# A change to a kernel

A Trainium2 kernel in raw Bass. Each change is traced through the code before it is run; then its result is given, and at the end why.

## The inputs

From the reference program:

~~~python
kernel_name = 'mk_seq_postln_d1_jaxref_r8_22b9d2'
_drawn_inputs = setup_inputs
def setup_inputs(seed: int=0):
    np.random.seed(seed)
    _w = jnp.asarray
    def _L0_attn_setup():
        import jax, jax.numpy as jnp
        import numpy as np
        B, S, E, H = (8, 128, 128, 16)
        EPS = 0.001
        key = jax.random.key(seed)
        ks = jax.random.split(key, 5)
        x = jax.random.normal(ks[0], (B, S, E), dtype=jnp.float32)
        Wq = jax.random.normal(ks[1], (E, E), dtype=jnp.float32) * 0.02
        Wk = jax.random.normal(ks[2], (E, E), dtype=jnp.float32) * 0.02
        Wv = jax.random.normal(ks[3], (E, E), dtype=jnp.float32) * 0.02
        rel_table = jax.random.normal(ks[4], (2 * S - 1, H), dtype=jnp.float32) * 0.02
        gamma = jnp.ones((E,), dtype=jnp.float32)
        beta = jnp.zeros((E,), dtype=jnp.float32)
        return {'x': x, 'Wq': Wq, 'Wk': Wk, 'Wv': Wv, 'rel_table': rel_table, 'gamma': gamma, 'beta': beta}
    _L0_attn_in = _L0_attn_setup()
    def _L0_ffn_setup():
        import jax, jax.numpy as jnp
        import numpy as np
        TOP_K = 4
        key = jax.random.key(seed)
        ks = jax.random.split(key, 5)
        B, T, D = (2, 128, 128)
        P, PD = (32, 32)
        return {'x': jax.random.normal(ks[0], (B, T, D), dtype=jnp.float32), 'hasher_w': jax.random.normal(ks[1], (PD, D), dtype=jnp.float32) * 0.03, 'keys': jax.random.normal(ks[2], (P, PD), dtype=jnp.float32) * 0.1, 'values_down': jax.random.normal(ks[3], (P, D, PD), dtype=jnp.float32) * 0.01, 'values_up': jax.random.normal(ks[4], (P, PD, D), dtype=jnp.float32) * 0.01, 'scale': jnp.full((1,), 0.1, dtype=jnp.float32)}
    _L0_ffn_in = _L0_ffn_setup()
    _d = {'L0_attn_x': _L0_attn_in['x'], 'L0_attn_Wq': _L0_attn_in['Wq'], 'L0_attn_Wk': _L0_attn_in['Wk'], 'L0_attn_Wv': _L0_attn_in['Wv'], 'L0_attn_rel_table': _L0_attn_in['rel_table'], 'L0_attn_gamma': _L0_attn_in['gamma'], 'L0_attn_beta': _L0_attn_in['beta'], 'L0_ffn_hasher_w': _L0_ffn_in['hasher_w'], 'L0_ffn_keys': _L0_ffn_in['keys'], 'L0_ffn_values_down': _L0_ffn_in['values_down'], 'L0_ffn_values_up': _L0_ffn_in['values_up'], 'L0_ffn_scale': _L0_ffn_in['scale']}
    _x0 = _d['L0_attn_x']
    _d['L0_attn_x'] = jax.random.normal(jax.random.fold_in(jax.random.key(seed), 1), (4, 512, 128), dtype=_x0.dtype)
    del _x0
    return _d
def setup_inputs(seed=0):
    import zlib
    import numpy as np
    out = dict(_drawn_inputs(seed))
    spreads = {'L0_attn_gamma': (1.0, 0.2), 'L0_attn_beta': (0.0, 0.1)}
    factors = {'L0_attn_Wq': 8.0,
     'L0_attn_Wk': 8.0,
     'L0_ffn_hasher_w': 42.005,
     'L0_ffn_keys': 41.407,
     'L0_ffn_values_down': 44.173,
     'L0_ffn_values_up': 40.714}
    for name, (base, spread) in spreads.items():
        noise = np.random.default_rng([zlib.crc32(name.encode()), seed]).standard_normal(out[name].shape)
        drawn = base * np.exp(spread * noise) if base else spread * noise
        out[name] = jnp.asarray(drawn.astype(out[name].dtype))
    for name, factor in factors.items():
        out[name] = (out[name] * factor).astype(out[name].dtype)
    return out
~~~

## The kernel

This version passes the check below. Parts that the changes do not touch are left out, as marked.

~~~python
import concourse.bass as bass
from concourse import mybir
from contextlib import ExitStack
def bass_postln_attention_product_key_ffn(nc, x, w_q, w_k, w_v, rel_table, gamma, beta,
                                          hasher_w, keys, values_down, values_up, ffn_scale, out):
    F32, BF16 = mybir.dt.float32, mybir.dt.bfloat16
    ALU, ACT, AX = mybir.AluOpType, mybir.ActivationFunctionType, mybir.AxisListType
    B, S, E = x.shape
    H = rel_table.shape[1]
    D = E // H
    P = 128
    C = S // P
    J = 4
# ... lines 14 to 20 left out
    PARTS = 3
# ... lines 22 to 24 left out
    LEAD = 7
    EARLY = (LEAD - 1) * C
# ... lines 27 to 39 left out
    with ctx:
# ... lines 41 to 54 left out
        scale_sb, half_scale = sb("scale_sb", [P, 1]), sb("half_scale", [P, 1])
# ... lines 56 to 58 left out
        parts = sb("parts", [P, B, 2, PARTS, S], BF16)
        resid = sb("resid", [P, 2, 2, S])
# ... lines 61 to 94 left out
        si_ps = pb("si_ps", [P, S])
# ... lines 96 to 100 left out
        rows_loaded, beta_loaded = sem("rows_loaded"), sem("beta_loaded")
# ... lines 102 to 104 left out
        x_turned, xt_copied, qk_made, v_made = sem("x_turned"), sem("xt_copied"), sem("qk_made"), sem("v_made")
        high_made, resid_made, v_copied = sem("high_made"), sem("resid_made"), sem("v_copied")
        first_mid, first_split, mid_made, low_made = sem("first_mid"), sem("first_split"), sem("mid_made"), sem("low_made")
        last_copied, last_resid = sem("last_copied"), sem("last_resid")
# ... lines 109 to 112 left out
        table_mm, table_copied = sem("table_mm"), sem("table_copied")
# ... lines 114 to 130 left out
        def maxima_of(t, u, more):
            if t == 0 and u < C:
                return [divmod(k, C) for k in range(EARLY + u * (C + 1), EARLY + (u + 1) * (C + 1))]
# ... lines 134 to 204 left out
        POOL_STEPS = ["bias", "aeps", "acentre", "apow", "ascale", "gamma", "resid", "beps", "bcentre", "bpow",
# ... lines 206 to 223 left out
        def qk_bank(b, a):
            return [(st_ps[:, 1, :], st_ps[:, 2, :]), (mi_ps[:, :], si_ps[:, :])][b % 2][a]
# ... lines 226 to 231 left out
        def split_count(b, a):
            return 2 * (b - 1) + a + 1
# ... lines 234 to 237 left out
        def rounds(engine, round_):
            for t, kind in enumerate(KINDS[:-1]):
# ... lines 240 to 244 left out
        def _(sp):
            def load_slice(t, g):
# ... lines 247 to 249 left out
                for a, stack in enumerate((q_stack, k_stack)):
# ... lines 251 to 272 left out
            def write_parts(b, heads, written):
                for i in range(PARTS):
                    for a in range(2):
                        if b:
                            sp.wait_ge(low_made, split_count(b, a))
                        else:
                            sp.wait_ge(*((high_made, a + 1), (first_mid, a + 1), (first_split, a + 1))[i])
                        rows = parts_dram[b, a, :, heads].rearrange("(i d) h s -> i h d s" if a == 0 else
                                                                   "(d i) h s -> i h d s", i=PARTS)
                        sp.dma_start(rows[i], parts[heads.start * D:heads.stop * D, b, a, i]).then_inc(written, 16)
# ... lines 283 to 293 left out
            sp.dma_start(gamma_sb[:], bass.AP(gamma.tensor, 0, [[0, P], [1, E]])).then_inc(rows_loaded, 16)
            sp.dma_start(scale_sb[:], bass.AP(ffn_scale.tensor, 0, [[0, P], [1, 1]])).then_inc(rows_loaded, 16)
# ... lines 296 to 333 left out
        def _(pool):
            def split_shift(t, g):
                n, m = t * G + g, neg_max[:, g % 2, :]
                pool.wait_ge(max_ready, n * (J * C) + J * C)
                if not (is0(t) and g == 0):
                    pool.wait_ge(misc_ready, shift_job(t, g - 1, is_misc) if g else shift_job(t - 1, G - 1, is_misc))
                    apart(pool)
                nc.gpsimd.tensor_copy(shift_parts[:, 0, :], m).then_inc(shift_chain, 1)
                pool.wait_ge(shift_chain, n * 3 + 1)
                nc.gpsimd.tensor_sub(shift_res[:], m, shift_parts[:, 0, :]).then_inc(shift_chain, 1)
                pool.wait_ge(shift_chain, n * 3 + 2)
                apart(pool)
                nc.gpsimd.tensor_copy(shift_parts[:, 1, :], shift_res[:]).then_inc(shift_chain, 1)
                pool.wait_ge(shift_chain, n * 3 + 3)
                nc.gpsimd.tensor_sub(shift_parts[:, 2, :], shift_res[:], shift_parts[:, 1, :]).then_inc(shift_split, 1)
            def fetch_values(t, g):
                if not is0(t):
                    pool.wait_ge(pv_done, (t - 1) * U + C * (g + 1))
                    apart(pool)
                first = HALF_TILE * (g % 2)
                nc.gpsimd.tensor_copy(v_cur[:, :, g * J:(g + 1) * J, first:first + D],
                                      v_all[:, :, g * J:(g + 1) * J, t, :]).then_inc(v_ready, 1)
            def norm(f, k, eps, dst, src, centre=True):
                made, done = (late_step, late_pool) if k == "c" else (dve_step, pool_step)
                m, v, scale = (late_mv, late_veps, late_rstd) if k == "c" else (mv, veps, rstd)
                pool.wait_ge(made, dve_at(f, k + "mv"))
                apart(pool)
                nc.gpsimd.tensor_scalar(v[:], m[:, :, 1], eps, None, ALU.add).then_inc(done, 1)
                if centre:
                    nc.gpsimd.tensor_tensor(dst, src, m[:, :, 0:1].to_broadcast([P, C, E]), ALU.subtract) \
                        .then_inc(done, 1)
                pool.wait_ge(done, pool_at(f, k + "eps"))
                nc.gpsimd.tensor_tensor(scale[:], v[:], minus_half[:], ALU.pow).then_inc(done, 1)
                if centre:
                    pool.wait_ge(done, pool_at(f, k + "pow"))
                    return nc.gpsimd.tensor_tensor(dst, dst, scale[:].unsqueeze(2).to_broadcast([P, C, E]), ALU.mult)
            def weigh(f, t, j):
                pool.wait_ge(hidden_made, hidden_count(f, j))
                if t < B:
                    pool.wait_ge(side_done, job(t, f"w{j}", is_side))
                else:
                    pool.wait_ge(tail_copied, TAIL_POOL.index(j) + 1)
                nc.gpsimd.tensor_tensor(hid[:, j], hid[:, j], w_rows[:, j], ALU.mult).then_inc(weighed, 1)
            def split_weights(f):
                pool.wait_ge(dve_step, dve_at(f, "w"))
                if f:
                    pool.wait_ge(side_ready, job(f, "wt", is_side))
                    apart(pool)
                nc.gpsimd.tensor_copy(w_parts[:, :, 0, :], w_tok[:]).then_inc(w_chain, 1)
                pool.wait_ge(w_chain, f * 3 + 1)
                nc.gpsimd.tensor_sub(w_res[:], w_tok[:], w_parts[:, :, 0, :]).then_inc(w_chain, 1)
                pool.wait_ge(w_chain, f * 3 + 2)
                nc.gpsimd.tensor_copy(w_parts[:, :, 1, :], w_res[:]).then_inc(w_chain, 1)
                pool.wait_ge(w_chain, f * 3 + 3)
                nc.gpsimd.tensor_sub(w_parts[:, :, 2, :], w_res[:], w_parts[:, :, 1, :]).then_inc(w_split, 1)
            def low_parts(b):
                for a in range(2):
                    pool.wait_ge(mid_made, split_count(b, a))
                    nc.gpsimd.tensor_sub(parts[:, b, a, 2, :], resid[:, b % 2, a], parts[:, b, a, 1, :]) \
                        .then_inc(low_made, 1)
            nc.gpsimd.memset(ident[:], 0.0).then_inc(consts_made, 1)
            pool.wait_ge(consts_made, 1)
            nc.gpsimd.affine_select(out=ident[:], in_=ident[:], compare_op=ALU.not_equal, fill=1.0, base=0,
                                    pattern=[[-1, P]], channel_multiplier=1).then_inc(consts_made, 1)
            two_ones = 1.0019378662109375
            pool.wait_ge(consts_made, 2)
            nc.gpsimd.memset(k_stack[64:P].bitcast(F32), two_ones).then_inc(stack_set, 1)
            pool.wait_ge(stack_set, 1)
            nc.gpsimd.memset(v_cur[:], 0.0).then_inc(consts_made, 1)
            nc.gpsimd.memset(minus_half[:], -0.5).then_inc(consts_made, 1)
            nc.gpsimd.memset(sim[:, :, NE:], FILLER)
            nc.gpsimd.memset(taken[:, :, TOPK:], FILLER).then_inc(consts_made, 1)
            nc.gpsimd.memset(shift_parts[:], 0.0).then_inc(consts_made, 1)
            pool.wait_ge(consts_made, 6)
            nc.gpsimd.tensor_copy(ident_bf[:], ident[:]).then_inc(consts_made, 1)
            for half in range(2):
                sums = v_cur[:].rearrange("p c (n k j) w -> p c n k j w", n=PAIRS, k=2)[:, :, :, half]
                last = HALF_TILE * half + D
                for n in range(PAIRS):
                    i = nc.gpsimd.memset(sums[:, :, n, :, last:last + 1], 1.0)
            i.then_inc(consts_made, 1)
            def add_beta(b):
                pool.wait_ge(x_turned, b + 1)
                nc.gpsimd.tensor_tensor(x_sb[:, b], x_sb[:, b], beta_sb[:].unsqueeze(1).to_broadcast([P, C, E]),
                                        ALU.add).then_inc(xb_ready, 1)
            pool.wait_ge(beta_loaded, 16)
            add_beta(0)
            add_beta(1)
            low_parts(1)
            low_parts(2)
# ... lines 424 to 435 stand in the diff
                if i:
                    pool.wait_ge(spread_made, i)
# ... lines 438 to 443 stand in the diff
                    fetch_values(t, G - 1)
                if experts and attention:
                    pool.wait_ge(misc_done, job(t, f"o{PAIRS - 1}", is_kept))
                    nc.gpsimd.tensor_tensor(z[:].rearrange("p c (h d) -> p c h d", d=D),
                                            attn[:].rearrange("p c (h d) -> p c h d", d=D),
                                            bias_v[:, :, :, f, :], ALU.add).then_inc(pool_step, 1)
                if attention:
                    split_shift(t, 1)
                if is0(t):
                    low_parts(B - 1)
                if experts:
                    norm(f, "a", EPS_ATTENTION, z[:], z[:]).then_inc(pool_step, 1)
                    pool.wait_ge(pool_step, pool_at(f, "ascale"))
                    nc.gpsimd.tensor_tensor(z[:], z[:], gamma_sb[:].unsqueeze(1).to_broadcast([P, C, E]),
                                            ALU.mult).then_inc(pool_step, 1)
                    pool.wait_ge(pool_step, pool_at(f, "gamma"))
                    nc.gpsimd.tensor_tensor(z[:], z[:], x_sb[:, f], ALU.add).then_inc(pool_step, 1)
                    norm(f, "b", EPS_LN, x1[:, f % 2], z[:]).then_inc(pool_step, 1)
                if attention:
                    split_shift(t, 2)
                    if more:
                        fetch_values(t + 1, 0)
                if experts:
                    pool.wait_ge(dve_step, dve_at(f, "top"))
                    nc.gpsimd.tensor_tensor(sdiff[:], sim[:, :, 0:NE], top[:, :, 0:1].to_broadcast([P, C, NE]),
                                            ALU.subtract).then_inc(pool_step, 1)
                if attention:
                    if more:
                        fetch_values(t + 1, 1)
                    split_shift(t, 3)
                if experts:
                    split_weights(f)
                    for j in range(SHIFT_AFTER):
                        weigh(f, t, j)
                if attention:
                    if more:
                        split_shift(t + 1, 0)
                        fetch_values(t + 1, 2)
                    if experts:
                        for j in range(SHIFT_AFTER, FJ):
                            weigh(f, t, j)
                            if late and j == NORM_AFTER:
                                late_norm(t - 2)
            def late_norm(f):
                pool.wait_ge(y_stored, f * 16 + 1)
                norm(f, "c", EPS_LN, y_out[:], y[:]).then_inc(y_made, 1)
            rounds(pool, round_)
            f = B - 1
            norm(f, "a", EPS_ATTENTION, None, None, centre=False)
            norm(f, "b", EPS_LN, None, None, centre=False)
            norm(f - 1, "c", EPS_LN, None, None, centre=False)
            pool.wait_ge(dve_step, dve_at(f, "top"))
            nc.gpsimd.tensor_tensor(sdiff[:], sim[:, :, 0:NE], top[:, :, 0:1].to_broadcast([P, C, NE]),
                                    ALU.subtract).then_inc(pool_step, 1)
            split_weights(f)
            for j in TAIL_POOL:
                weigh(f, B, j)
            norm(f, "c", EPS_LN, None, None, centre=False)
            pool.wait_ge(late_pool, pool_at(f, "cpow"))
            pool.wait_ge(y_stored, f * 16 + 1)
            for c in SECOND_HALF:
                i = nc.gpsimd.tensor_scalar(y_out[:, c, :], y[:, c, :], late_mv[:, c, 0:1], late_rstd[:, c:c + 1],
                                            ALU.subtract, ALU.mult)
            i.then_inc(half_made, 1)
        @block.scalar
        def _(act):
            def copy(dst, src, scale=1.0):
                return nc.scalar.activation(dst, src, ACT.Copy, scale=scale)
            def middle_parts(b):
                for a in range(2):
                    act.wait_ge(*((last_resid, 2 - a) if b == B - 1 else (resid_made, 2 * b + a + 1)))
                    copy(parts[:, b, a, 1, :], resid[:, b % 2, a]).then_inc(mid_made if b else first_mid, 1)
            def x_copy(b):
                act.wait_ge(x_turned, b + 1)
                copy(x_t(b), turned_bank(b)).then_inc(xt_copied, 1)
            def high_parts(b):
                for a in range(2):
                    act.wait_ge(qk_made, 2 * b + a + 1)
                    copy(parts[:, b, a, 0, :], qk_bank(b, a)).then_inc(high_made, 1)
            for dst, src, loaded in ((wq_sb, w_q, proj_loaded[0]), (wk_sb, w_k, proj_loaded[1]), (wv_sb, w_v, proj_loaded[2])):
                nc.scalar.dma_start(dst[:], src).then_inc(loaded, 16)
            x_copy(0)
            x_copy(1)
            high_parts(0)
            middle_parts(0)
            x_copy(2)
            x_copy(3)
            high_parts(1)
            middle_parts(1)
            high_parts(2)
            act.wait_ge(table_mm, 1)
            copy(rel_t[:], mi_ps[:, :]).then_inc(table_copied, 1)
            act.wait_ge(table_mm, 2)
            copy(keys_t[:], si_ps[0:PD, 0:NE]).then_inc(table_copied, 1)
            middle_parts(2)
            act.wait_ge(table_mm, 3)
            copy(sim_w[:], si_ps[:, 0:NE]).then_inc(table_copied, 1)
            def bias_copy(g):
                act.wait_ge(bias_mm, g - CG + 2)
                if g >= CG + 2:
                    act.wait_ge(bias_turned, g - CG - 1)
                n = constant_from((g + 1) * J - 1) + 1
                turned = bias_t[:, g % 2, :].rearrange("p (a r) -> p r a", r=H)
                made = bias_banks(g)[0][:, 0:n * HPB].rearrange("p (r a) -> p r a", r=n)
                copy(turned[:, 0:n, :], made)
                copy(turned[:, n:, :], made[:, n - 1:n, :].to_broadcast([P, H - n, HPB])).then_inc(bias_copied, 1)
            def bias_keep(g):
                act.wait_ge(bias_turned, g - CG + 1)
                copy(bias_v[:, :, g * J:(g + 1) * J].rearrange("p c j b d -> p c (j b d)"),
                     bias_banks(g)[1].rearrange("p (c n) -> p c n", c=C)).then_inc(bias_kept, 1)
            def bias_spread():
                act.wait_ge(bias_mm, 1)
                n = CG * J * B * D
                copy(bias_v[:, :, 0:CG * J].rearrange("p c h b d -> p c (h b d)"),
                     st_ps[:, 2, 0:n].unsqueeze(1).to_broadcast([P, C, n])).then_inc(bias_kept, 1)
            def shift_copy(t, g):
                act.wait_ge(misc_ready, shift_job(t, g, is_misc))
                if not (is0(t) and g == 0):
                    act.wait_ge(shift_loaded[(g - 1) % G], 16 * (t if g == 0 else t + 1))
                copy(shift_rows[:, :], mi_bf[0:PARTS * J * C, 0:P]).then_inc(misc_done, 1)
            mi_bf, si_bf = mi_ps[:, :].bitcast(BF16), si_ps[:, :].bitcast(BF16)
            bias_spread()
# ... lines 566 to 581 stand in the diff
                if j == 0 and not (is0(t) and u < 2):
                    act.wait_ge(pv_done, n - 1)
                nc.scalar.activation(probs[:, u % 2, j, :], st_ps[:, score_bank(u * J + j), :], ACT.Exp,
                                     scale=SCORE_SCALE).then_inc(probs_ready, 1)
            def o_copy(t, n, in_round):
                act.wait_ge(pv_done, t * U + 2 * C * (n + 1))
                if not (is0(t) and n == 0):
                    name = f"o{(n - 1) % PAIRS}"
                    act.wait_ge(*((side_ready, job(in_round, name, is_side)) if is_side(name) else
                                  (misc_ready, job(in_round, name, is_misc))))
                copy(o_sb[:], ov_ps[:]).then_inc(o_copied, 1)
            def expert_copy(t, name):
                f = t - 1
                if name == "x1t":
                    act.wait_ge(misc_ready, job(t, name, is_misc))
                    copy(x1_t[:], mi_ps[:]).then_inc(misc_done, 1)
                    return
                if name == "sim":
                    act.wait_ge(misc_ready, job(t, name, is_misc))
                    copy(sim[:, :, 0:NE], mi_ps[:, 0:C * NE].rearrange("p (c n) -> p c n", c=C)).then_inc(misc_done, 1)
                    return
                if name == "wt":
                    act.wait_ge(side_ready, job(t, name, is_side))
                    copy(w_t[:], si_bf[0:PARTS * NE, 0:S]).then_inc(side_done, 1)
                elif name in SPREAD:
                    j = int(name[1:])
                    act.wait_ge(side_ready, job(t, name, is_side))
                    if t > 1:
                        act.wait_ge(weighed, hidden_count(f - 1, j))
                    copy(w_rows[:, j], si_ps[:]).then_inc(side_done, 1)
                else:
                    act.wait_ge(misc_ready, job(t, name, is_misc))
                    j = int(name[4:])
                    nc.scalar.activation(tanh_sb[:, j % 3, :], mi_ps[:], ACT.Tanh, scale=0.5).then_inc(act_step, 1)
            def round_(t, attention, experts, more, late):
                def copies(half):
                    for name in half:
                        if name.startswith("shift") and here(name, attention, experts, more, late):
                            shift_copy(*((t, int(name[5:])) if name != "shift0" else (t + 1, 0)))
                        elif name in ("x1t", "sim", "wt") + SPREAD or name.startswith("down"):
                            if here(name, attention, experts, more, late):
                                expert_copy(t, name)
                for u in range(U):
                    before, behind = jobs_at((attention, experts, more, late), u)
                    if attention:
# ... lines 627 to 635 stand in the diff
                        o_copy(t, 0, t)
                    copies(before)
                    if u == 8 and experts:
                        act.wait_ge(pool_step, pool_at(t - 1, "sdiff"))
                        nc.scalar.activation(sexp[:], sdiff[:], ACT.Exp).then_inc(act_step, 1)
                    if attention:
                        exp(t, u, J - 1)
                    copies(behind)
            rounds(act, round_)
            def tail_gate(j):
                act.wait_ge(tail_down, TAIL_DOWN.index(j) + 1)
                nc.scalar.activation(tail_tanh(j), tail_down_bank(j), ACT.Tanh, scale=0.5).then_inc(act_step, 1)
            act.wait_ge(pv_done, B * U)
            act.wait_ge(side_ready, job(B - 1, "o0", is_side))
            copy(o_sb[:], ov_ps[:]).then_inc(o_copied, 1)
            expert_copy(B, "x1t")
            expert_copy(B, "sim")
            tail_gate(0)
            act.wait_ge(pool_step, pool_at(B - 1, "sdiff"))
            nc.scalar.activation(sexp[:], sdiff[:], ACT.Exp).then_inc(act_step, 1)
            tail_gate(1)
            tail_gate(2)
            tail_gate(3)
            tail_gate(7)
            tail_gate(4)
            tail_gate(5)
            expert_copy(B, "wt")
            tail_gate(6)
            for n, j in enumerate(TAIL_POOL):
                act.wait_ge(tail_spread, j + 1)
                copy(w_rows[:, j], tail_bank(j)).then_inc(tail_copied, 1)
            act.wait_ge(half_made, 1)
            apart(act)
            nc.scalar.dma_start(half_of(out[B - 1], 1), y_out[:, C // 2:]).then_inc(y_stored, 16)
        @block.vector
        def _(dve):
            nc.vector.memset(q_stack[64:P].bitcast(F32), 0.0).then_inc(rows_cleared, 1)
            def resids(b):
                for a in range(2):
                    dve.wait_ge(high_made, 2 * b + a + 1)
                    nc.vector.tensor_sub(resid[:, b % 2, a], qk_bank(b, a), parts[:, b, a, 0, :]).then_inc(resid_made, 1)
            def v_copy(b):
                dve.wait_ge(v_made, b + 1)
                nc.vector.tensor_copy(v_all[:, :, :, b, :].rearrange("p c h d -> p (c h) d"),
                                      v_bank(b).rearrange("p (n d) -> p n d", d=D)).then_inc(v_copied, 1)
            resids(0)
            for a in range(2):
                dve.wait_ge(first_mid, a + 1)
                nc.vector.tensor_sub(parts[:, 0, a, 2, :], resid[:, 0, a], parts[:, 0, a, 1, :]).then_inc(first_split, 1)
            v_copy(0)
            resids(1)
            v_copy(1)
            resids(2)
            v_copy(2)
            v_copy(3)
            def maximum(t, pos, c):
                n, g = t * U + pos, (pos // J) % G
                dve.wait_ge(sm_ready, C * n + c + 1)
                if pos % J == 0 and c == 0 and not (is0(t) and pos // J < 2):
                    dve.wait_ge(shift_split, t * G + pos // J - 1)
                col = (pos % J) * C + c
                nc.vector.tensor_reduce(neg_max[:, g % 2, col:col + 1], sm_ps[:, c % 2, :], AX.X, ALU.max,
                                        negate=True).then_inc(max_ready, 1)
            for k in range(EARLY):
                maximum(0, *divmod(k, C))
            def attend(t, n, in_round):
                name = f"o{n}"
                if is_side(name):
                    dve.wait_ge(side_ready, job(in_round, name, is_side))
                else:
                    dve.wait_ge(misc_ready, job(in_round, name, is_misc))
                bank, done = (si_ps, side_done) if is_side(name) else (mi_ps, misc_done)
                o = bank[:].rearrange("p (c j k w) -> p c j k w", c=C, j=J, k=2)
                nc.vector.reciprocal(rsum[:], o[:, :, :, :, D]).then_inc(rsum_ready, 1)
                dve.wait_ge(rsum_ready, t * PAIRS + n + 1)
                for k in range(2):
                    g = 2 * n + k
                    i = nc.vector.tensor_tensor(attn[:, :, g * J * D:(g + 1) * J * D].rearrange("p c (j d) -> p c j d", d=D),
                                                o[:, :, :, k, 0:D], rsum[:, :, :, k].unsqueeze(3).to_broadcast([P, C, J, D]),
                                                ALU.mult)
# ... lines 716 to 767 left out
            def share(f):
# ... lines 769 to 771 left out
                step(nc.vector.scalar_tensor_tensor(out=w_tok[:], in0=wexp[:], scalar=half_scale[:, 0:1],
                                                    in1=winv[:].unsqueeze(2).to_broadcast([P, C, NE]),
                                                    op0=ALU.mult, op1=ALU.mult))
            def expert_steps(t, u, s, place):
# ... lines 776 to 786 left out
                elif at == place["stats_b"]:
                    dve.wait_ge(pool_step, pool_at(f, "resid"))
# ... lines 789 to 898 left out
            for half, chunks in enumerate((FIRST_HALF, SECOND_HALF)):
# ... lines 900 to 919 left out
        def _(pe):
# ... lines 921 to 927 left out
            def make_qk(b, a):
                pe.wait_ge(xt_copied, b + 1)
                if b >= 2:
                    pe.wait_ge(high_made, 2 * (b - 2) + a + 1)
                    pe.wait_ge(resid_made, 2 * (b - 2) + a + 1)
                nc.tensor.matmul(qk_bank(b, a), (wq_sb, wk_sb)[a][:], x_t(b), start=True, stop=True).then_inc(qk_made, 1)
# ... lines 934 to 941 left out
            def tiled(dst, weights, moving, **flags):
# ... lines 943 to 952 left out
            def maximum_scores(t, pos, c, product=tiled):
# ... lines 954 to 961 left out
            def scores(t, u, j):
# ... lines 963 to 967 left out
                tiled(st_ps[:, score_bank(k), :], k_stack[:, g * J + j, kc * P:(kc + 1) * P],
# ... lines 969 to 989 left out
            def up(f, j, in_round):
# ... lines 991 to 995 left out
                for c in range(C):
                    i = tiled(si_ps[:, c * P:(c + 1) * P], hid[:, j, c * P:(c + 1) * P], up_sb[:, j, :],
# ... lines 998 to 1012 left out
            def misc(t, name, kind):
# ... lines 1014 to 1018 left out
                if is0(t) and name == "shift1":
                    pe.wait_ge(last_copied, 2)
# ... lines 1021 to 1047 left out
                elif name == "sim":
                    pe.wait_ge(misc_done, job(t, "x1t", is_kept))
                    for c in range(C):
                        i = tiled(bank[:, c * NE:(c + 1) * NE], x1_t[:, c * P:(c + 1) * P], sim_w[:],
                                  start=True, stop=True)
                elif name == "wt":
                    pe.wait_ge(w_split, f + 1)
                    pe.wait_ge(spread_made, PARTS)
                    for c in range(C):
                        i = tiled_turn(si_bf[0:PARTS * NE, c * P:(c + 1) * P],
                                       w_parts[:, c].rearrange("p i n -> p (i n)"), ident_bf[:])
                elif name in SPREAD:
                    pe.wait_ge(side_done, job(t, "wt", is_side))
                    i = spread_weights(bank[:, :], int(name[1:]))
                else:
                    j = int(name[4:])
                    if j == 0:
                        pe.wait_ge(experts_loaded, 32)
                    i = tiled(mi_ps[:], down_sb[:, j * NJ:(j + 1) * NJ, :].rearrange("k n d -> k (n d)"), x1_t[:],
                              start=True, stop=True)
                i.then_inc(ready, 1)
            def spread_weights(bank, j, product=tiled):
                return product(bank, spread[:, j].rearrange("r n p -> r (n p)"), w_t[:], start=True, stop=True)
            early = [divmod(k, C) for k in range(EARLY)]
            def early_maxima(n, most=J * C + 2, product=whole):
                for _ in range(n):
                    if early and EARLY - len(early) < most:
                        maximum_scores(0, *early.pop(0), product=product)
            def bias_turn(g):
                pe.wait_ge(bias_copied, g - CG + 1)
                pe.wait_ge(v_copied, B) if g == CG else pe.wait_ge(bias_kept, g - CG + 1)
                for c in range(C):
                    i = turn(bias_banks(g)[1][:, c * P:(c + 1) * P], bias_t[:, g % 2, c * P:(c + 1) * P], ident[:])
                i.then_inc(bias_turned, 1)
            def bias_product(g, kc):
                n = constant_from((g + 1) * J - 1) + 1
                for j in range(J):
                    h = g * J + j
                    window = bass.AP(rel_t, S - 1 - HPB * h + (P // H) * kc, [[pitch, P], [HPB, n], [-1, HPB]])
                    i = nc.tensor.matmul(bias_banks(g)[0][j * TILE:(j + 1) * TILE, 0:n * HPB],
                                         v_all[:, kc, h].rearrange("p b d -> p (b d)"), window,
                                         start=(kc == 0), stop=(kc == C - 1))
                if kc == C - 1:
                    i.then_inc(bias_mm, 1)
            pe.wait_ge(consts_made, 2)
            turn_x(0)
            turn_x(1)
            pe.wait_ge(proj_loaded[0], 16)
            make_qk(0, 0)
            pe.wait_ge(proj_loaded[1], 16)
            make_qk(0, 1)
            turn_x(2)
            turn_x(3)
            pe.wait_ge(proj_loaded[2], 16)
            make_v(0)
            make_qk(1, 0)
            make_qk(1, 1)
            make_v(1)
            make_qk(2, 0)
            make_qk(2, 1)
            make_v(2)
            pe.wait_ge(high_made, 4)
            pe.wait_ge(resid_made, 4)
            pe.wait_ge(rel_loaded, 16)
            for n in range(NWIN // P):
                i = turn(mi_ps[:, n * P:(n + 1) * P], rel_win[:, n, :], ident[:])
            i.then_inc(table_mm, 1)
            make_v(3)
            pe.wait_ge(keys_loaded, 32)
            turn(si_ps[0:PD, 0:NE], keys_sb[:], ident[0:NE, 0:NE]).then_inc(table_mm, 1)
            pe.wait_ge(xt_copied, B)
            early_maxima(2)
            pe.wait_ge(table_copied, 2)
            nc.tensor.matmul(si_ps[:, 0:NE], hasher_sb[:], keys_t[:], start=True, stop=True).then_inc(table_mm, 1)
            early_maxima(2)
            pe.wait_ge(v_copied, B)
            pe.wait_ge(high_made, 6)
            pe.wait_ge(resid_made, 6)
            for kc in range(C):
                i = nc.tensor.matmul(st_ps[:, 2, 0:CG * J * B * D], rel_t[:, LAST:LAST + P],
                                     v_all[:, kc, 0:CG * J].rearrange("p h b d -> p (h b d)"),
                                     start=(kc == 0), stop=(kc == C - 1))
                early_maxima(1)
            i.then_inc(bias_mm, 1)
            for g in range(CG, G):
# ... lines 1133 to 1149 stand in the diff
            def round_(t, attention, experts, more, late):
                kind = (attention, experts, more, late)
                def jobs(half):
                    for name in half:
                        if here(name, *kind):
                            misc(t, name, kind)
                for u in range(U):
                    before, behind = jobs_at(kind, u)
                    todo = maxima_of(t, u, more) if attention else []
                    def maxima(k):
                        for pos_c in todo[k:k + 1] if k < C - 1 else todo[k:]:
                            maximum_scores(t, *pos_c)
                    def score(*heads):
                        for j in heads:
                            if attention:
                                scores(t, u, j)
                    spread = not any(here(n, *kind) and n[:2] in ("do", "up") for n in jobs_at(kind, u - 1)[1]) \
                        and not (is0(t) and u == 0)
                    score(*range(1 + spread))
                    maxima(0)
                    if is0(t) and u == 0:
                        pe.wait_ge(bias_copied, G - CG)
                    score(*range(1 + spread, 3))
                    maxima(1)
                    if u and attention:
                        values(t, u - 1)
                    elif u == 0 and experts:
                        values(t - 1, U - 1)
                    maxima(2)
                    jobs(before)
                    score(3)
                    maxima(3)
                    jobs(behind)
            rounds(pe, round_)
            def keep_running(bank, n):
                for _ in range(n):
                    nc.tensor.matmul(bank, ident_bf[:], k_stack[:, 0, :], start=True, stop=True)
            def tail_spreading(j):
                spread_weights(tail_bank(j), j, product=whole).then_inc(tail_spread, 1)
            def tail_first_layer(j):
                nc.tensor.matmul(tail_down_bank(j), down_sb[:, j * NJ:(j + 1) * NJ, :], x1_t[:],
                                 start=True, stop=True).then_inc(tail_down, 1)
            f = B - 1
            values(f, U - 1)
            pe.wait_ge(hidden_made, hidden_count(f - 1, FJ - 1))
            pe.wait_ge(o_copied, B * PAIRS)
            for c in range(C):
                i = turn(mi_ps[:, c * P:(c + 1) * P], o_sb[:, c * P:(c + 1) * P], ident[:])
            i.then_inc(misc_ready, 1)
            for j in range(FJ):
                up(f - 1, j, B)
            keep_running(st_ps[:, 0, :], 8)
            misc(B, "x1t", TAIL)
            keep_running(st_ps[:, 0, :], 3)
            misc(B, "sim", TAIL)
            tail_first_layer(0)
            tail_first_layer(1)
            tail_first_layer(2)
            tail_first_layer(3)
            tail_first_layer(7)
            keep_running(ov_ps[:, :], 8)
            pe.wait_ge(hidden_made, hidden_count(f, 0))
            tail_first_layer(4)
            pe.wait_ge(hidden_made, hidden_count(f, 1))
            tail_first_layer(5)
            misc(B, "wt", TAIL)
            pe.wait_ge(hidden_made, hidden_count(f, 2))
            tail_first_layer(6)
            pe.wait_ge(side_done, job(B, "wt", is_side))
            tail_spreading(0)
            tail_spreading(1)
            pe.wait_ge(hidden_made, hidden_count(f, 3))
            tail_spreading(2)
            pe.wait_ge(hidden_made, hidden_count(f, 7))
            tail_spreading(3)
            tail_product(0)
            tail_spreading(4)
            tail_product(1)
            tail_spreading(5)
            tail_product(2)
# ... lines 1230 to 1258 left out
~~~

## The check

Each version is built for the chip and then run in the instruction-level simulator with its race detector on. The run must end, and the outputs must be finite and agree with the reference within bounds. A version can fail by a data race, a semaphore race, a deadlock, NaN or inf, wrong values, a read of memory that it has not written, or a refusal by the build. The simulator fills memory that was never written with NaN and refuses most reads of bytes that still belong to an earlier tile.

## Change 1, to the kernel above

~~~diff
--- before.py
+++ after.py
@@ -424,12 +424,7 @@
             pool.wait_ge(v_copied, B)
             for g in range(G):
                 fetch_values(0, g)
-            split_shift(0, 0)
-            for n, a in enumerate((1, 0)):
-                pool.wait_ge(last_copied, n + 1)
-                nc.gpsimd.tensor_sub(resid[:, 1, a], resid[:, 1, a], parts[:, B - 1, a, 0, :]).then_inc(last_resid, 1)
             add_beta(2)
-            add_beta(3)
             for i in range(PARTS):
                 rows = slice(i * NE, (i + 1) * NE)
                 pool.wait_ge(consts_made, 8)
@@ -438,6 +433,11 @@
                 nc.gpsimd.tensor_copy(spread[rows], ident[rows, rows].rearrange("r (j n) -> r j n", j=FJ).unsqueeze(3)
                                       .to_broadcast([NE, FJ, NJ, PD])).then_inc(spread_made, 1)
             pool.wait_ge(spread_made, PARTS)
+            add_beta(3)
+            split_shift(0, 0)
+            for n, a in enumerate((1, 0)):
+                pool.wait_ge(last_copied, n + 1)
+                nc.gpsimd.tensor_sub(resid[:, 1, a], resid[:, 1, a], parts[:, B - 1, a, 0, :]).then_inc(last_resid, 1)
             def round_(t, attention, experts, more, late):
                 f = t - 1
                 if attention and not is0(t):
@@ -566,16 +566,14 @@
             bias_copy(CG)
             bias_copy(G - 1)
             shift_copy(0, 0)
+            def last_parts(a):
+                act.wait_ge(qk_made, 2 * B - a)
+                copy(parts[:, B - 1, a, 0, :], qk_bank(B - 1, a)).then_inc(high_made, 1)
+                act.wait_ge(low_made, split_count(1, a))
+                copy(resid[:, 1, a], qk_bank(B - 1, a)).then_inc(last_copied, 1)
             bias_keep(CG)
+            last_parts(1)
             bias_keep(G - 1)
-            def last_parts():
-                for n, a in enumerate((1, 0)):
-                    act.wait_ge(qk_made, 2 * B - 1 + n)
-                    copy(parts[:, B - 1, a, 0, :], qk_bank(B - 1, a)).then_inc(high_made, 1)
-                    act.wait_ge(low_made, split_count(1, a))
-                    copy(resid[:, 1, a], qk_bank(B - 1, a)).then_inc(last_copied, 1)
-                act.wait_ge(rows_loaded, 32)
-                copy(half_scale[:], scale_sb[:], 0.5).then_inc(table_copied, 1)
             def exp(t, u, j):
                 n = t * U + u
                 act.wait_ge(scores_ready, J * n + j + 1)
@@ -627,9 +625,11 @@
                         for j in range(J - 1):
                             exp(t, u, j)
                     if u == 0 and is0(t):
-                        last_parts()
+                        last_parts(0)
                     if u == 3 and is0(t):
                         middle_parts(B - 1)
+                        act.wait_ge(rows_loaded, 32)
+                        copy(half_scale[:], scale_sb[:], 0.5).then_inc(table_copied, 1)
                     if u == 0 and experts:
                         o_copy(t - 1, PAIRS - 1, t - 1)
                     if u == 2 * C and attention:
@@ -1133,17 +1133,16 @@
                 for kc in range(C):
                     bias_product(g, kc)
                     early_maxima(1, product=tiled)
-            early_maxima(EARLY, J * C, tiled)
+            early_maxima(EARLY, J * C + 2, tiled)
+            make_qk(B - 1, 1)
             pe.wait_ge(consts_made, 8)
             pe.wait_ge(shift_split, 1)
             turn(mi_bf[:, 0:P], shift_parts[:].rearrange("p i n -> p (i n)"), ident_bf[:]).then_inc(misc_ready, 1)
             early_maxima(1, EARLY)
             bias_turn(CG)
-            early_maxima(1, EARLY)
-            make_qk(B - 1, 1)
-            early_maxima(1, EARLY)
+            early_maxima(2, EARLY)
             bias_turn(G - 1)
-            early_maxima(1, EARLY)
+            early_maxima(2, EARLY)
             pe.wait_ge(misc_done, 1)
             make_qk(B - 1, 0)
             early_maxima(EARLY, EARLY)
~~~

### Trace

1. Hunks, in order.
 - Pool, first: `split_shift(0, 0)` and the `last_resid` loop leave their place after `fetch_values(0, g)`. `add_beta(3)` leaves too. Touches shift_parts, resid[:,1], x_sb[:,3].
 - Pool, second: after `pool.wait_ge(spread_made, PARTS)` come add_beta(3), split_shift(0,0), then the last_resid loop.
 - Scalar, first: `last_parts(a)` handles one side. `last_parts(1)` (si_ps) sits between bias_keep(CG) and bias_keep(G-1). Touches qk_made, high_made, low_made, last_copied.
 - Scalar, second: `last_parts(0)` (mi_ps) at u == 0; the half_scale copy with its rows_loaded wait moves to u == 3.
 - PE: the early-maxima cap goes from 16 to 18, and `make_qk(B - 1, 1)` moves ahead of the consts_made/shift_split waits and of bias_turn(CG). Later early_maxima calls become (2, EARLY). Touches si_ps, sm_ps, qk_made.

2. Sizes: B=4, S=512, P=128, C=4, J=4, EARLY=24. Scalar calls bias_copy for CG and G-1 only, and PE loops `range(CG, G)`. With H=16, G=4, so CG=2.

3. Pool: can the new order starve anyone? Before the moved block Pool waits for v_copied 4, x_turned 3, consts_made 8 (its own), spread_made 1..3 (its own) and x_turned 4. All come from PE/DVE work issued before PE's first wait for shift_split. split_shift(0,0) then needs max_ready 16, from k=0..15. PE waits `shift_split, 1` only after issuing 18 maxima, so that wait is met.

4. add_beta(3) writes x_sb[:,3] in place after `x_turned` 4, the same guard as before. Its xb_ready increment is still the fourth one. Nothing changes in meaning.

5. Pool's last_resid loop, first trip n=0, a=1: waits last_copied 1, now from last_parts(1). Second trip a=0: last_copied 2, from last_parts(0) at u=0. The Scalar order is 1 then 0, matching the loop. middle_parts(3) at u=3 waits `last_resid, 2 - a`: a=0 needs 2, a=1 needs 1. Each names the right subtraction.

6. Scalar counts: `act.wait_ge(qk_made, 2 * B - a)` gives 7 for a=1 and 8 for a=0. PE makes six products for b=0..2, then (3,1) as the seventh and (3,0) as the eighth. Correct. The low_made wait is split_count(1,1)=2 and split_count(1,0)=1; low_parts(1) is the last reader of resid[:,1,a], and it waited for mid_made, so Scalar's and Pool's earlier reads of resid[:,1,1] are finished.

7. Could last_parts(1) sit in a cycle? It needs the seventh product, which PE now issues before its shift_split wait. bias_keep(CG) needs bias_turned 1, and PE reaches bias_turn(CG) after shift_split 1. bias_turn(G-1) needs bias_copied 2 and bias_kept 2 (bias_spread and bias_keep(CG)), both ahead of last_parts(1) on Scalar. PE's `misc_done, 1` comes from shift_copy(0,0), also ahead. make_qk(3,0) then gives 8, and last_parts(0) at u=0 finds it. No cycle.

8. half_scale: the table_copied increment becomes 4 at u=3 of round 0 instead of u=0. The reader is `share(f)`, for experts at t ≥ 1; what orders it is in left-out lines. A late increment on the same counter keeps its number, since the first three come earlier on Scalar.

9. PE maxima cap: the early calls use most=J*C+2=18 by default. Allowing k=16 and 17 earlier needs the g=1 stack slice. In the old code k=16 and k=17 were also issued ahead of make_qk(3,1), so they cannot depend on it; DVE's shift_split wait begins only at pos//J = 2, and EARLY ends at pos 5. They do now precede PE's shift_split wait, but Pool's path to split_shift needs no PE output behind them.

10. Now si_ps. qk_bank(3,1) is `si_ps[:, :]`. Who used that bank last before the new place? PE: `turn(si_ps[0:PD, 0:NE], ...)` (table_mm 2), then `nc.tensor.matmul(si_ps[:, 0:NE], hasher_sb[:], keys_t[:], ...)` (table_mm 3). Scalar reads the latter by `copy(sim_w[:], si_ps[:, 0:NE]).then_inc(table_copied, 1)`, raising table_copied to 3. Does anything make PE wait for that read before it overwrites the whole bank?

11. Waits in make_qk(3,1): xt_copied 4, high_made 2*(1)+1+1=4, resid_made 4. High part 4 belongs to high_parts(1) on Scalar, before the sim_w copy. PE's waits after the hasher matmul are v_copied 4 (DVE), high_made 6 (high_parts(2), before the table copies) and resid_made 6 (DVE). `table_copied, 2` was waited before the hasher matmul and reaches only the keys copy. The bias products carry no wait at all: the loop over g, kc is printed in full.

12. Could the maxima carry the order indirectly? maximum_scores' waits are left out; its inputs are stack slices and sm_ps. sm_ps is freed by DVE's max_ready, whose printed waits for these k are sm_ready alone. The slices come through SP from write_parts, whose waits are high_made, first_mid, first_split and low_made. Even low_made 4 goes back to mid_made 4, that is middle_parts(2), which stands before sim_w's copy on Scalar. No printed chain includes table_copied 3.

13. How was it closed before? The old place came after bias_turn(CG), which has `pe.wait_ge(bias_copied, g - CG + 1)`, value 1. bias_copy(CG) is after the sim_w copy on Scalar's strict FIFO queue, so that wait carried the sim_w read. The new place is ahead of bias_turn(CG), and the intervening waits (consts_made 8, shift_split) also stand behind it. The cover is gone.

14. In time the sim_w copy probably ends long before, since PE does eight bias-product passes and many maxima first. Values would then be right; yet the accesses, a Scalar read and a PE write of bank si_ps, stay unordered. The Trainium skill's PSUM page says different engines on one bank and quadrant must be guarded by semaphore, as the hardware neither arbitrates nor stalls.

15. mi_ps: the shift turn and make_qk(3,0) keep their guards (table_copied 2 and misc_done 1). Later users of si_ps in round 0 sit behind misc waits; `last_copied, 2` at shift1 is printed, others are left out. last_parts(1) now comes earlier, which only helps.

16. Weighing: counts and progress hold. The fault is the lost edge between the sim_w copy's read of si_ps and make_qk(3,1)'s write. It exists on every schedule as a missing order, and a race detector should report it before any output is compared. What remains open is a wait inside maximum_scores' unseen lines. The forecast is a data race on si_ps.

Verdict before the run: it fails with a data race (chance of passing: 22 in 100).

### Result

The version failed with a data race.

~~~text
PsumBankConflict: PSUM bank conflict (core 0): PE WRITE(si_ps) and the earlier Activation READ(si_ps) both use PSUM bank 7, partitions 0-31, and nothing orders them: the earlier instruction is Activation instruction #22 and engine PE is only synchronized with Activation instructions through #19.
Prior Instruction I-780 : ACT Activation wait:S[table_mm]>=3 out=[dt.float32@sim_w_set:[[32, 128], [1, 32]]] in=[dt.float32@si_ps_set:[[512, 128], [1, 32]], 0, 1, 0] func=ActivationFunctionType.Copy  update:S[table_copied]++1
Current Instruction I-2743 :  PE Matmult wait:S[resid_made]>=4 out=[dt.float32@si_ps_set:[[512, 128], [1, 512]]] in=[dt.float32@hid_set+1536:[[4096, 128], [1, 512]], dt.float32@wk_sb_set:[[128, 128], [1, 128]]] start_tensor_calc=True stop_tensor_calc=True tile_size=(128, 128) tile_position=(0, 0)  update:S[qk_made]++1
~~~

## Trying a fix

Steps 10 to 13 found it: the current line's `Matmult` is `make_qk(B - 1, 1)`, the prior line's read is the `sim_w` copy. Counting Activation's three DMAs, #22 is that copy and #19 the `keys_t` copy, PE's `table_copied, 2`; count 3 is missing.

~~~diff
--- before.py
+++ after.py
@@ -1135,4 +1135,5 @@
                     early_maxima(1, product=tiled)
             early_maxima(EARLY, J * C + 2, tiled)
+            pe.wait_ge(table_copied, 3)
             make_qk(B - 1, 1)
             pe.wait_ge(consts_made, 8)
~~~

The third `table_copied` increment belongs to the `sim_w` copy, so the wait orders its read before the write of `si_ps`. That copy needs only `table_mm` 3 and `middle_parts(2)`, so no cycle forms. The fourth increment follows the other three on Scalar, so the count stays safe. The risk is a second hidden fault in the left-out waits on `si_ps`, stack slices or `half_scale`; it looks small. Chance of passing: 87 in 100.

The patched version passed the check.

The run confirms that the wait orders the two accesses and that the rest of the change passes with it; it was not run on a chip. The patch cures the fault and keeps every hunk. It gives up the freedom to start that product, and the shift turn behind it on PE, before the `sim_w` copy ends. `make_qk(B - 1, 0)` needs no such mend, since `pe.wait_ge(misc_done, 1)` precedes it. No hunk was tested alone.

## Why change 1 failed

The rule that decides the case comes from the message and the Trainium skill's PSUM page: accesses of two engines to one bank and quadrant need a semaphore between them. Before the change, `bias_turn(CG)` supplied it: its wait on `bias_copied` carried Scalar's earlier `sim_w` read by program order. That page adds that an overlap on a chip raises an error and corrupts reads.

The trace in hindsight. Step 10 decided the case by asking what holds PE back from the `sim_w` read, and steps 11 to 13 hold. Step 12 rested on left-out lines of `maximum_scores`, and step 16 kept that doubt open; the message settles it. Step 14's timing was a guess and stays unmeasured. The progress arguments of steps 3 and 7 fit the patched version, which keeps those orders. The trace named no second fault, and the passing run showed none.

To carry over. When a PSUM access moves ahead of another job on its own engine's queue, list the waits it leaves behind and check whether one of them carried another engine's last access to that bank and quadrant by program order, even if it names a different counter and a different buffer.
